# A change to a kernel

A Trainium2 kernel in raw Bass. Each change is traced through the code before it is run; then its result is given, and at the end why.

## The inputs

From the reference program:

~~~python
kernel_name = 'mk_sandwich_d1_jaxref_r4_b545b0'
~~~

The reference program's inputs, by name, type and shape:

~~~text
L0_attn_X: float32 [2, 2048, 512]
L0_attn_ln_w: float32 [512]
L0_attn_ln_b: float32 [512]
L0_attn_W_in: float32 [512, 1536]
L0_attn_b_in: float32 [1536]
L0_attn_W_out: float32 [512, 512]
L0_attn_b_out: float32 [512]
L0_ffn_gate_w: float32 [512, 8]
L0_ffn_w1: float32 [8, 512, 256]
L0_ffn_b1: float32 [8, 256]
L0_ffn_w2: float32 [8, 256, 512]
L0_ffn_b2: float32 [8, 512]
L0_ffn_shared_w1: float32 [512, 512]
L0_ffn_shared_b1: float32 [512]
L0_ffn_shared_w2: float32 [512, 512]
L0_ffn_shared_b2: float32 [512]
~~~

## The kernel

This version passes the check below. Parts that the changes do not touch are left out, as marked.

~~~python
from contextlib import ExitStack
import numpy as np
import concourse.bass as bass
from concourse import mybir
P = 128
F32 = mybir.dt.float32
F32R = mybir.dt.float32r
U32 = mybir.dt.uint32
I32 = mybir.dt.int32
AX = mybir.AxisListType
ALU = mybir.AluOpType
ACT = mybir.ActivationFunctionType
EPS = 1e-5
THETA = 10000.0
KB = 1024
EARLY = (1, 3, 5, 6, 7)
def sandwich_kernel(nc, X, ln_w, ln_b, W_in, b_in, W_out, b_out, gate_w, w1, b1, w2, b2,
                    sw1, sb1, sw2, sb2, b_q, rope_tok, rope_feat, identity, before, bias_parts,
                    out):
    B, S, D = X.shape
    E, _, H = w1.shape
    SH = sw1.shape[1]
    N = B * S
    KD, KH, KS = D // P, H // P, SH // P
    GT = 4
    G = GT * P
    NG = N // G
    GB = NG // B
    NT = N // P
    R = P
    NRT = 2 * NT + E
    PRE = NRT - 2
    NX = 4
# ... lines 34 to 63 stand in the diff
            t = nc.alloc_sbuf_tensor_at(name, shape, dt, offset=base + kept[0])
            n = 4
            for s in shape[1:]:
                n *= s
            kept[0] += (n + 31) // 32 * 32
            assert kept[0] <= int(207.8 * KB), kept[0]
            return t
        def sem(name):
# ... lines 72 to 77 stand in the diff
        half, ones = keep("half", [P, 8]), keep("ones", [P, 1])
        bst, mv = keep("bst", [P, GT, 6]), keep("mv", [P, NG, GT, 2])
        vp, rs, nm = keep("vp", [P, 2, GT]), keep("rs", [P, NG, 2, GT]), keep("nm", [P, NG, GT])
        ssq, rn = [keep(f"ssq{i}", [P, 1]) for i in range(2)], [keep(f"rn{i}", [P, 1]) for i in range(2)]
        acol = keep("acol", [P, B, KD])
        zst, zmv = keep("zst", [P, GT, 6]), keep("zmv", [P, GT, 2])
        zv, zr, znm = keep("zv", [P, GT]), keep("zr", [P, GT]), keep("znm", [P, NG, GT])
# ... lines 85 to 98 stand in the diff
        h_lo = [at(f"h_lo{i}", 56 + 16 * i, [P, KD, G], F32R) for i in range(2)]
        xg = [at(f"xg{i}", 80 + 8 * i, [P, GT, D]) for i in range(2)]
# ... lines 101 to 122 left out
        lgt = at("lgt", 104, [P, G])
        gwp = at("gwp", 106, [P, KD, P], F32R)
        n_hi, n_lo = at("n_hi", 160, [P, KD, G], F32R), at("n_lo", 168, [P, KD, G], F32R)
# ... lines 126 to 134 stand in the diff
        hot_q = [at(f"hot_q{i}", 135 + HT * P * 4 / KB * i, [P, HT, P], F32R) for i in range(2)]
        hot_a = [at(f"hot_a{i}", 139 + HT * NRT * 4 / KB * i, [P, HT, NRT], F32R) for i in range(2)]
        zero_q, zero_a = at("zero_q", 141.25, [P, P], F32R), at("zero_a", 141.75, [P, 2 * IDW], F32R)
        at_f = at("at_f", 142.375, [P, NT, 2])
        tiles, tiles_to, base_e, one_e = (at(n, 142.625 + i / 32, [P, E]) for i, n in enumerate(
            ("tiles", "tiles_to", "base_e", "one_e")))
        a_f, q_f = (at(n, 142.75 + i / 4, [P, 2, NT]) for i, n in enumerate(("a_f", "q_f")))
        slot_i, a_i, q_i = (at(n, 143.25 + i / 4, [P, 2, NT], I32) for i, n in enumerate(("slot_i", "a_i", "q_i")))
        slot_f, owner_f = at("slot_f", 134, [P, 2, NT]), at("owner_f", 129, [P, NRT])
# ... lines 144 to 170 stand in the diff
        gl, sp_, o_ = bank[2], bank[3:5], bank[5:8]
        rank_ps, ids_ps = bank[2], bank[0]
        xt_ps, th_ps, h_ps, oe_ps = bank[0:2], (bank[2], bank[7]), bank[3:5], bank[5:7]
        def q_use(g, m):
            return KD * g + m + (1 if g > GB else 0)
# ... lines 176 to 190 left out
        f_use = {what: n for n, what in enumerate(f_order)}
        f_buf = {n: n % 2 for n in range(len(f_order))}
# ... lines 193 to 202 stand in the diff
        w_hi_done, w_split = sem("w_hi_done"), sem("w_split")
        o_raw_in, wo_hi_done, wo_split = sem("o_raw_in"), sem("wo_hi_done"), sem("wo_split")
# ... lines 205 to 214 left out
        q_full, q_free = sem("q_full"), sem("q_free")
# ... lines 216 to 223 left out
        x2_stored, n3_stored, f_stored = [sem(f"x2_stored{i}") for i in range(2)], sem("n3_stored"), [sem(f"f_stored{i}") for i in range(2)]
# ... lines 225 to 227 left out
        s_in, s_hi_done, s_split = [sem(f"s_in{i}") for i in range(2)], sem("s_hi_done"), sem("s_split")
        s_full, s_free, hs_hi_done, hs_split = sem("s_full"), sem("s_free"), sem("hs_hi_done"), sem("hs_split")
        step, marks_ready, counts_full, exp_ready, gap_ready = (
            sem("step"), sem("marks_ready"), sem("counts_full"), sem("exp_ready"), sem("gap_ready"))
# ... lines 232 to 235 left out
        row_in, may_gather = [sem(f"row_in{i}") for i in range(NX)], sem("may_gather")
        xt_full, xt_free, x_hi_done = sem("xt_full"), sem("xt_free"), sem("x_hi_done")
        hp_full, hp_free, hc_free = sem("hp_full"), sem("hp_free"), sem("hc_free")
# ... lines 239 to 253 stand in the diff
            chunks = [W_in[k * P:(k + 1) * P, (1 + c) * D:(2 + c) * D] for c in range(2) for k in range(KD)]
            chunks += [W_in[k * P:(k + 1) * P, 0:D] for k in range(KD)]
# ... lines 256 to 316 left out
            def load_s(i, lo):
                sp.dma_start(lo[:, :, :].rearrange("p k h -> p (k h)").bitcast(F32), ws_dram[i]).then_inc(s_in[i], 16)
            sp.wait_ge(q_stored[0], 16 * NG // 2)
            sp.wait_ge(q_full, q_use(NG - 2, KD - 1) + 1)
            load_q(0)
            sp.wait_ge(q_rotated, NG)
            sp.wait_ge(q_free, 2 + q_use(NG - 1, KD - 1) + 1)
# ... lines 324 to 326 left out
            sp.wait_ge(q_full, q_use(NG - 1, KD - 1) + 1)
# ... lines 328 to 330 left out
            def store_f(g, j):
                n = f_use[g, j]
                sp.wait_ge(o_free, 3 + o_use["o", g, j] + 1)
                sp.dma_start(f_tiles[GT * g + j], fo[f_buf[n]][:, :]).then_inc(f_stored[f_buf[n]], 16)
            for s in range(NG):
# ... lines 336 to 341 stand in the diff
                    store_f(g, 1)
                sp.wait_ge(x2_ready, GT * (s + 1))
                sp.dma_start(out_groups[s], z[s % 2][:, :, :]).then_inc(x2_stored[s % 2], 16)
# ... lines 345 to 352 left out
                sp.dma_start(n3_groups[s], n3[:, :, :]).then_inc(n3_stored, 16)
            def load_expert(e):
                for i in range(2):
# ... lines 356 to 361 stand in the diff
            load_expert(5)
            sp.wait_ge(n3_ready, GT * NG)
            sp.dma_start(n3_groups[s], n3[:, :, :]).then_inc(n3_stored, 16)
# ... lines 365 to 372 left out
            sp.wait_ge(s_full, h_use(7, KS - 1) + 1)
# ... lines 374 to 378 left out
            sp.wait_ge(f_stored[1], 16 * sum(b == 1 for b in f_buf.values()))
            sp.wait_ge(t2_full, t2_use(s, KD) + 1)
            load_expert(6)
            store_f(7, 2)
# ... lines 383 to 425 stand in the diff
                c, k = (n // KD, n % KD)
# ... lines 427 to 430 left out
                dst = wkv_hi[:, c, k, :] if c < 2 else wq_hi[:, k, :]
                act.activation(dst, stage[n][:, :], ACT.Copy).then_inc(w_hi_done, 1)
            def front_split(f, u):
                for k in range(KD):
# ... lines 435 to 438 left out
                    act.activation(hb[k % 2][:, :], tp[k % 2][:, :], ACT.Identity, bias=lnb[:, k:k + 1],
                                   scale=lnw[:, k:k + 1]).then_inc(tp_free, 1)
                    if k == 0 and f >= 2:
                        act.wait_ge(q_full, q_use(f - 2, KD - 1) + 1)
# ... lines 443 to 494 left out
            def first_norm(g, js):
                act.wait_ge(nm_ready, g + 1)
                act.wait_ge(x_in[g % 2], 16 * (NG // 2 + g // 2 + 1))
                for j in js:
                    if g >= 1:
                        act.wait_ge(o_free, 3 + o_use["y", g - 1, j] + 1)
                    act.activation(n1[:, j, :], xg[g % 2][:, j, :], ACT.Identity, bias=nm[:, g, j:j + 1],
                                   scale=rs[:, g, 1, j:j + 1]).then_inc(n1_raw, 1)
# ... lines 503 to 516 left out
            def norm_x2(g):
# ... lines 518 to 521 left out
                for j in range(GT):
                    act.activation(n3[:, j, :], z[g % 2][:, j, :], ACT.Identity, bias=xnm[:, j:j + 1],
                                   scale=xr_[:, j:j + 1]).then_inc(n3_ready, 1)
# ... lines 525 to 543 left out
            for s in range(NG):
# ... lines 545 to 556 left out
                what, g = fill.get(s, (None, None))
# ... lines 558 to 579 left out
            act.activation(gd[:, :], gd[:, :], ACT.Exp).then_inc(exp_ready, 1)
# ... lines 581 to 585 left out
            def x_hi_part(i, u):
                act.wait_ge(xt_full, i + 1)
                act.activation(x_hi[u][:, :], xt_ps[u][:, :], ACT.Copy).then_inc(x_hi_done, 1)
            def gelu_e(i, u):
                act.wait_ge(hc_free, i + 1)
                act.activation(hg[u][:, :], hc[u][:, :], ACT.Gelu).then_inc(hp_free, 1)
# ... lines 592 to 607 stand in the diff
                if n >= 2:
                    act.wait_ge(hc_split, n - 1)
                act.activation(hsc[m % 2][:, :], sp_[m % 2][:, :], ACT.Gelu, bias=sb1c[:, m:m + 1]).then_inc(sc_free, 1)
                if m == 0 and i > 0:
                    act.wait_ge(fc_full, GT * i)
                act.wait_ge(sc_free, 2 + n + 1)
                act.activation(hc_hi[:, m, :], hsc[m % 2][:, :], ACT.Copy).then_inc(hc_hi_done, 1)
# ... lines 615 to 654 stand in the diff
            def done(ins):
                count[0] += 1
                ins.then_inc(step, 1)
                dve.wait_ge(step, count[0])
            def bc(ap, shape):
                return ap.to_broadcast(shape)
            def by_expert(ap):
                return bc(ap.rearrange("p (e o) -> p e o", o=1), [P, E, NT])
            def lo_part(n):
                c, k = (n // KD, n % KD)
                hi, lo = (wkv_hi[:, c, k, :], wkv_lo[:, c, k, :]) if c < 2 else (wq_hi[:, k, :], wq_lo[:, k, :])
                dve.wait_ge(w_hi_done, n + 1)
                dve.tensor_tensor(lo, stage[n][:, :], hi.bitcast(F32), ALU.subtract).then_inc(w_split, 1)
# ... lines 668 to 836 left out
            def f_out(g, j):
                n, o = f_use[g, j], o_use["o", g, j]
                u = f_buf[n]
                before_it = sum(f_buf[i] == u for i in range(n))
                if before_it:
                    dve.wait_ge(f_stored[u], 16 * before_it)
# ... lines 843 to 848 stand in the diff
                z_tile(s, 1)
# ... lines 850 to 871 left out
            def expert_lo(es):
                for e in es:
                    for i in range(2):
                        dve.wait_ge(we_hi_done, 2 * w_order.index(e) + i + 1)
                        lo = we[:, e, 2 * i + 1, :]
# ... lines 877 to 929 left out
            done(dve.tensor_tensor(owner_cmp[:, :, :], bc(iota_a[:, :].rearrange("p (a o) -> p a o", o=1), [P, NRT, E]),
                                   bc(tiles_to[:, :].rearrange("p (o e) -> p o e", o=1), [P, NRT, E]), ALU.is_ge))
# ... lines 932 to 937 stand in the diff
            def per_tile(x, w):
                return bc(x.rearrange("p (o w) -> p o w", o=1), [P, HT, w])
            dve.sem_inc(hot_used, 2)
            for b in range(2 * NT // HT):
# ... lines 942 to 949 left out
                if b in (4, 7, 10, 13):
# ... lines 951 to 970 stand in the diff
            def x_lo_part(i, u):
# ... lines 972 to 974 left out
            def h_out(i, u, e):
# ... lines 976 to 979 left out
                dve.tensor_tensor(hc[u][:, :], h_ps[u][:, 0:H], row, ALU.add).then_inc(hc_free, 1)
# ... lines 981 to 984 left out
            def o_out(i, u, e):
                if i >= NRO:
                    dve.wait_ge(r_stored[i % NRO], 16 * (i // NRO))
                dve.wait_ge(oe_full, i + 1)
# ... lines 989 to 1007 left out
            def nc_lo_parts(i):
                for k in range(KD):
                    dve.wait_ge(nc_hi_done, KD * i + k + 1)
                    dve.tensor_tensor(nc_lo[:, k, :], tp[k % 2][:, :], nc_hi[:, k, :].bitcast(F32), ALU.subtract)\
                       .then_inc(tc_free, 1)
            def hc_lo_part(i, m):
# ... lines 1014 to 1075 stand in the diff
            def front_rs(f):
                pool.wait_ge(var_ready, f + 1)
                pool.tensor_tensor(rs[:, f, :, :], vp[:, :, :], half[:, 0:2 * GT].rearrange("p (c t) -> p c t", c=2),
                                   ALU.pow).then_inc(rs_ready, 1)
# ... lines 1080 to 1085 left out
            def rnorm(g, j):
                pool.wait_ge(ssq_ready, GT * g + j + 1)
                pool.tensor_tensor(rn[j % 2][:, :], ssq[j % 2][:, :], half[:, 0:1], ALU.pow).then_inc(rn_ready, 1)
# ... lines 1089 to 1147 left out
            def split_s(i, hi, lo):
                for h in range(2):
                    pool.wait_ge(s_hi_done, 2 * (1 - i) + h + 1)
# ... lines 1151 to 1156 left out
            for s in range(NG):
# ... lines 1158 to 1163 left out
                if s == 0:
                    split_s(1, s2_hi, s2_lo)
# ... lines 1166 to 1208 stand in the diff
                for j in range(GT):
                    last = pe.transpose(dst[:, j * P:(j + 1) * P], src[:, j, k * P:(k + 1) * P], ident[:, :])
                return last
# ... lines 1212 to 1217 left out
            def turn(f):
                pe.wait_ge(h_normed, f + 1)
                for k in range(KD):
                    n = KD * f + k
                    pe.wait_ge(tp_free, n + 1)
                    transposes(tp[n % 2], hn, k).then_inc(tp_full, 1)
# ... lines 1224 to 1305 left out
            def shared_h(g, m):
# ... lines 1307 to 1312 left out
                dst = sp_[n % 2][:, :]
# ... lines 1314 to 1325 left out
            for s in range(NG):
# ... lines 1327 to 1334 left out
                what, g = fill.get(s, (None, None))
# ... lines 1336 to 1396 left out
            def o_of(i, u, e):
# ... lines 1398 to 1404 left out
                last.then_inc(oe_full, 1)
# ... lines 1406 to 1420 left out
                o_of(i - 1, 1 - u, e_before)
            h_turn(PRE, PRE % 2)
            o_of(PRE, PRE % 2, e)
            def late_turn(i):
                pe.wait_ge(n3c_in[i % 2], 16 * (i // 2 + 1))
                for k in range(KD):
                    pe.wait_ge(tc_free, KD * i + k + 1)
                    transposes(tp[k % 2], n3c[i % 2], k).then_inc(tc_full, 1)
            def late_h(i):
                pe.wait_ge(tc_free, 2 + KD * (i + 1))
                for m in range(KS):
                    n = KS * i + m
                    pe.wait_ge(sc_free, n + 1)
# ... lines 1434 to 1439 left out
            def late_o(i):
                pe.wait_ge(hc_split, KS * (i + 1))
                for j in range(GT):
                    n = GT * i + j
                    pe.wait_ge(fc_free, n + 1)
                    c = slice(j * P, (j + 1) * P)
                    product(oe_ps[n % 2][:, :], lambda k: hc_hi[:, k, c], lambda k: hc_lo[:, k, c],
                            lambda k: c2_hi[:, k, :], lambda k: c2_lo[:, k, :]).then_inc(fc_full, 1)
            pe.wait_ge(xt_free, NRT)
# ... lines 1449 to 1470 left out
def kernel(**inputs):
# ... lines 1472 to 1475 left out
    Bn, S, D = a["L0_attn_X"].shape
# ... lines 1477 to 1491 left out
    E = a["L0_ffn_b2"].shape[0]
# ... lines 1493 to 1504 left out
~~~

## The check

Each version is built for the chip and then run in the instruction-level simulator with its race detector on. The run must end, and the outputs must be finite and agree with the reference within bounds. A version can fail by a data race, a semaphore race, a deadlock, NaN or inf, wrong values, a read of memory that it has not written, or a refusal by the build. The simulator fills memory that was never written with NaN and refuses most reads of bytes that still belong to an earlier tile.

## Change 1, to the kernel above

~~~diff
--- before.py
+++ after.py
@@ -34,30 +34,31 @@
     HT = 4
     NRO = 3
     IDW = NRT + 8
+    NW = D + 2
     assert D == 4 * P and G == 512 and SH == D and H == 2 * P and E == 8 and NG == 8 and GB == 4
     LATE = tuple(g for g in range(NG) if g not in EARLY)
     def grouped(ap):
         return ap.rearrange("(g t p) d -> g p t d", p=P, t=GT)
     x_groups = grouped(X.rearrange("b s d -> (b s) d"))
     out_groups = grouped(out.rearrange("b s d -> (b s) d"))
+    out_tiles = out.rearrange("b s d -> (b s) d").rearrange("(t p) d -> t p d", p=P)
     def dram(name, shape):
         return nc.dram_tensor(name, shape, F32, kind="Internal").ap()
-    n3_dram, f_dram = dram("n3_scratch", (N, D)), dram("f_scratch", (N, D))
+    n3_dram, f_dram = dram("n3_scratch", (N, NW)), dram("f_scratch", (N + 4 * P, D))
     q_dram = dram("q_scratch", (NG, P, KD * G))
-    r_dram = dram("routed_scratch", (2 * N + NRT, D))
-    r_groups = [grouped(r_dram[c * N:(c + 1) * N, :]) for c in range(2)]
     we_dram = dram("expert_scratch", (E, 2, P, KD * H))
     ws_dram = dram("shared_scratch", (2, P, KD * SH))
     b2_dram = dram("b2_scratch", (E, D))
-    n3_groups = grouped(n3_dram)
-    f_tiles = f_dram.rearrange("(t p) d -> t p d", p=P)
-    f_groups = grouped(f_dram)
+    n3_groups = grouped(n3_dram[:, 0:D])
+    gates_out = n3_dram[:, D:NW].rearrange("(t p) c -> p t c", p=P)
+    f_tiles = f_dram[0:N, :].rearrange("(t p) d -> t p d", p=P)
+    f_groups = grouped(f_dram[0:N, :])
     tok_groups = grouped(rope_tok)
     feat_groups = rope_feat.rearrange("c p (g t) -> g p c t", t=G)
     ctx = ExitStack()
     with ctx:
         base = (nc.sbuf_base + 31) // 32 * 32
-        kept = [200 * KB]
+        kept = [int(200.125 * KB)]
         def at(name, kb, shape, dt=F32):
             return nc.alloc_sbuf_tensor_at(name, shape, dt, offset=base + int(kb * KB))
         def keep(name, shape, dt=F32):
@@ -72,6 +73,7 @@
             return ctx.enter_context(nc.semaphore(name))
         bank = [ctx.enter_context(nc.psum_tensor(f"bank{i}", [P, 512], F32)) for i in range(8)]
         ident = keep("ident", [P, P])
+        upper_at = kept[0]
         upper, ones_f = keep("upper", [P, P]), keep("ones_f", [P, P])
         pick = keep("pick", [P, E])
         lnw, lnb, bq, sb1c = (keep(n, [P, KD]) for n in ("lnw", "lnb", "bq", "sb1c"))
@@ -85,14 +87,22 @@
         xst, xmv = keep("xst", [P, GT, 6]), keep("xmv", [P, GT, 2])
         xv, xr_, xnm = keep("xv", [P, GT]), keep("xr_", [P, GT]), keep("xnm", [P, GT])
         gw = keep("gw", [P, KD, E])
+        lg_at = kept[0]
         lg = keep("lg", [P, GT, E])
         mx, mi = keep("mx", [P, GT, 8]), keep("mi", [P, GT, 8], U32)
+        tops_at = kept[0]
         tops, top_at = keep("tops", [P, NT, 2]), keep("top_at", [P, NT, 2], U32)
-        picked = keep("picked", [P, 2, NT])
+        picked = keep("picked", [P, NT, 2])
         owner, ids, dst = keep("owner", [P, NRT], I32), keep("ids", [P, NRT], U32), keep("dst", [P, NRT], U32)
-        iota_e, iota_a, iota_q = keep("iota_e", [P, E]), keep("iota_a", [P, NRT]), keep("iota_q", [P, P])
+        iota_e, iota_a = keep("iota_e", [P, E]), keep("iota_a", [P, NRT])
+        iota_q_at = kept[0]
+        iota_q = keep("iota_q", [P, P])
         iota_c, token = keep("iota_c", [P, NT]), keep("token", [P, NT])
         gd = keep("gd", [P, NT])
+        spare = nc.alloc_sbuf_tensor_at("spare", [P, NRT], F32, offset=base + upper_at)
+        second = nc.alloc_sbuf_tensor_at("second", [P, NRT], F32, offset=base + lg_at)
+        gate_of = nc.alloc_sbuf_tensor_at("gate_of", [P, NRT], F32, offset=base + tops_at)
+        prior = nc.alloc_sbuf_tensor_at("prior", [P, NRT], I32, offset=base + iota_q_at)
         wkv_hi, wkv_lo = at("wkv_hi", 0, [P, 2, KD, D], F32R), at("wkv_lo", 16, [P, 2, KD, D], F32R)
         wq_hi, wq_lo = at("wq_hi", 32, [P, KD, D], F32R), at("wq_lo", 40, [P, KD, D], F32R)
         h_hi = [at(f"h_hi{i}", 48 + 16 * i, [P, KD, G], F32R) for i in range(2)]
@@ -126,9 +136,10 @@
         s1_hi, s1_lo = at("s1_hi", 112, [P, KD, SH], F32R), at("s1_lo", 120, [P, KD, SH], F32R)
         s2_hi, s2_lo = at("s2_hi", 144, [P, KS, D], F32R), at("s2_lo", 152, [P, KS, D], F32R)
         NHS = 3
-        hs = [at(f"hs{i}", 176 + 2 * i, [P, G]) for i in range(NHS)]
-        hs_hi, hs_lo = at("hs_hi", 182, [P, KS, G], F32R), at("hs_lo", 190, [P, KS, G], F32R)
-        fo = [at("fo0", 198, [P, D]), at("fo1", 110, [P, D])]
+        hs = [at(f"hs{i}", 176.125 + 2 * i, [P, G]) for i in range(NHS)]
+        hs_hi, hs_lo = at("hs_hi", 182.125, [P, KS, G], F32R), at("hs_lo", 190.125, [P, KS, G], F32R)
+        fo = [at("fo0", 198.125, [P, D]), at("fo1", 110, [P, D])]
+        zero_d = at("zero_d", 72, [P, D])
         m1, m2, ms, upto, total, slot, mk = (at(n, 128 + i, [P, E, NT]) for i, n in enumerate(
             ("m1", "m2", "ms", "upto", "total", "slot", "mk")))
         owner_cmp = at("owner_cmp", 130, [P, NRT, E])
@@ -144,27 +155,24 @@
         id_c, id_sum, id_add = at("id_c", 128, [P, 2, NRT]), at("id_sum", 128.5625, [P, NRT]), at("id_add", 129.5, [P, NRT])
         we = at("we", 0, [P, E, 4, KD * H], F32R)
         b2b = at("b2b", 144, [P, E, D])
-        xr = [at(f"xr{i}", 160 + 2 * i, [P, D]) for i in range(NX)]
-        b1b = at("b1b", 168, [P, E, H])
-        x_hi, x_lo = ([at(f"{n}{i}", kb_ + 2 * i, [P, D], F32R) for i in range(2)] for n, kb_ in (("x_hi", 176), ("x_lo", 180)))
-        hg = [at(f"hg{i}", 184 + i, [P, H]) for i in range(2)]
-        hc = [at(f"hc{i}", 186 + i, [P, H]) for i in range(2)]
-        g_hi, g_lo = ([at(f"{n}{i}", kb_ + i, [P, H], F32R) for i in range(2)] for n, kb_ in (("g_hi", 188), ("g_lo", 190)))
-        ro = [at(f"ro{i}", 192 + 2 * i, [P, D]) for i in range(NRO)]
-        NR = 3
-        r1, r2 = ([at(f"{n}_{i}", kb_ + 8 * i, [P, GT, D]) for i in range(NR)] for n, kb_ in (("r1", 0), ("r2", 24)))
-        fsh = [at(f"fsh{i}", 48 + 8 * i, [P, GT, D]) for i in range(2)]
-        n3c = [at(f"n3c{i}", 64 + 8 * i, [P, GT, D]) for i in range(2)]
+        xr = [at(f"xr{i}", 160 + 2.03125 * i, [P, NW]) for i in range(NX)]
+        b1b = at("b1b", 168.125, [P, E, H])
+        x_hi, x_lo = ([at(f"{n}{i}", kb_ + 2 * i, [P, D], F32R) for i in range(2)] for n, kb_ in (("x_hi", 176.125), ("x_lo", 180.125)))
+        hg = [at(f"hg{i}", 184.125 + i, [P, H]) for i in range(2)]
+        hc = [at(f"hc{i}", 186.125 + i, [P, H]) for i in range(2)]
+        g_hi, g_lo = ([at(f"{n}{i}", kb_ + i, [P, H], F32R) for i in range(2)] for n, kb_ in (("g_hi", 188.125), ("g_lo", 190.125)))
+        ro = [at(f"ro{i}", 192.125 + 2 * i, [P, D]) for i in range(NRO)]
+        f = [at(f"f{g}", 8 * g, [P, GT, D]) for g in range(NG)]
+        n3c = [at(f"n3c{i}", kb_, [P, GT, D]) for i, kb_ in enumerate((128, 64, 72))]
         nc_hi, nc_lo = at("nc_hi", 80, [P, KD, G], F32R), at("nc_lo", 88, [P, KD, G], F32R)
         c1_hi, c1_lo = at("c1_hi", 96, [P, KD, SH], F32R), at("c1_lo", 104, [P, KD, SH], F32R)
         c2_hi, c2_lo = at("c2_hi", 112, [P, KS, D], F32R), at("c2_lo", 120, [P, KS, D], F32R)
-        c_raw = [at(f"c_raw{i}", 128 + 8 * i, [P, KD, SH]) for i in range(2)]
+        c_raw = [at(f"c_raw{i}", kb_, [P, KD, SH]) for i, kb_ in enumerate((136, 164))]
         hsc = [at(f"hsc{i}", 144 + 2 * i, [P, G]) for i in range(2)]
         hc_hi, hc_lo = at("hc_hi", 148, [P, KS, G], F32R), at("hc_lo", 156, [P, KS, G], F32R)
-        f = [at(f"f{i}", 164 + 8 * i, [P, GT, D]) for i in range(2)]
-        y = [at(f"y{i}", 180 + 8 * i, [P, GT, D]) for i in range(2)]
-        fst, fmv = at("fst", 196, [P, GT, 6]), at("fmv", 196.25, [P, GT, 2])
-        fv, fr, fnm = (at(n, 196.5 + i / 32, [P, GT]) for i, n in enumerate(("fv", "fr", "fnm")))
+        fst, fmv = at("fst", 192.125, [P, NT, 6]), at("fmv", 193, [P, NT, 2])
+        fr, fnm = at("fr", 193.25, [P, NT]), at("fnm", 193.5, [P, NT])
+        fv = at("fv", 193.75, [P, NT])
         tp = bank[0:2]
         NB_KV = 4
         kv_ps, q_ps = bank[2:6], bank[6:8]
@@ -193,10 +201,32 @@
         f_buf[len(f_order) - 1] = 0
         def h_use(g, m):
             return KS * h_order.index(g) + m
+        assert len(LATE) == 3
+        e_tiles = [(g, j) for g in EARLY for j in range(GT)]
+        places = [(what, i, m) for i in range(len(LATE)) for what in ("h", "o") for m in range(GT)]
+        def beside(counts):
+            upto = [sum(counts[:n]) for n in range(len(counts) + 1)]
+            assert upto[-1] == len(e_tiles)
+            return {what: e_tiles[upto[n]:upto[n + 1]] for n, what in enumerate(places)}
+        measured = beside((0, 0, 0, 2, 1, 1, 1, 1, 2, 2, 2, 2, 0, 0, 0, 0, 2, 2, 1, 1, 0, 0, 0, 0))
+        normed_in = beside((0, 0, 0, 0, 0, 0, 1, 1, 1, 1, 1, 1, 2, 2, 1, 1, 0, 1, 1, 1, 2, 2, 1, 0))
+        runs = {(what, i, m): [[(LATE[i], m)]] * (what == "o") + [[(g, c) for c in range(GT)] for g, j in measured[what, i, m]
+                                                                  if j == GT - 1] for what, i, m in places}
+        fv_order = [run for what in places for run in runs[what]]
+        fv_use = {run[0]: n for n, run in enumerate(fv_order)}
+        fnm_order = [tile for run in fv_order for tile in run]
+        fnm_use = {tile: n for n, tile in enumerate(fnm_order)}
+        y_of, tile_before = {}, []
+        for what, i, m in places:
+            y_of[what, i, m] = tile_before + normed_in[what, i, m]
+            tile_before = [(LATE[i], m)] if what == "o" else []
+        y_order = [tile for what in places for tile in y_of[what]] + tile_before
+        y_use = {tile: n for n, tile in enumerate(y_order)}
+        f_loads = (EARLY[0], LATE[0], EARLY[1], EARLY[2], LATE[1], EARLY[3], LATE[2], EARLY[4])
         w_order = (3, 4, 0, 5, 1, 2, 7, 6)
         front_in, consts_in, late_in, rows_in = sem("front_in"), sem("consts_in"), sem("late_in"), sem("rows_in")
         consts_set, iotas_set = sem("consts_set"), sem("iotas_set")
-        HALF_SET, ONES_SET, PICK_SET, GATE_ZERO, ZEROS_SET = range(1, 6)
+        HALF_SET, ONES_SET, PICK_SET, GATE_ZERO, F_ZERO, ZEROS_SET = range(1, 7)
         x_in = [sem(f"x_in{i}") for i in range(2)]
         rt_in, rf_in = [sem(f"rt_in{i}") for i in range(2)], [sem(f"rf_in{i}") for i in range(2)]
         raw_in = [sem(f"raw_in{i}") for i in range(KD + 2)]
@@ -239,15 +269,15 @@
         th_full, th_free, g_hi_done = sem("th_full"), sem("th_free"), sem("g_hi_done")
         oe_full, oe_free = sem("oe_full"), sem("oe_free")
         r_stored, dst_ready = [sem(f"r_stored{i}") for i in range(NRO)], sem("dst_ready")
+        zero_stored, gates_ready, gates_stored = sem("zero_stored"), sem("gates_ready"), sem("gates_stored")
+        gate_ready, r_gated, r_landed = sem("gate_ready"), sem("r_gated"), sem("r_landed")
         c_split = sem("c_split")
-        n3c_in, fsh_in = ([sem(f"{n}{i}") for i in range(2)] for n in ("n3c_in", "fsh_in"))
-        got = [sem(f"got{i}") for i in range(NR)]
+        n3c_in, f_in = [sem(f"n3c_in{i}") for i in range(len(LATE))], [sem(f"f_in{i}") for i in range(NG // 2)]
         tc_full, tc_free, nc_hi_done = sem("tc_full"), sem("tc_free"), sem("nc_hi_done")
         sc_full, sc_free, hc_hi_done, hc_split = sem("sc_full"), sem("sc_free"), sem("hc_hi_done"), sem("hc_split")
-        fc_full, fc_free, f_done = sem("fc_full"), sem("fc_free"), sem("f_done")
-        fv_ready, fr_ready, fnm_ready, y_normed = (
-            sem(n) for n in ("fv_ready", "fr_ready", "fnm_ready", "y_normed"))
-        stored = [sem(f"stored{i}") for i in range(2)]
+        fc_full, fc_free = sem("fc_full"), sem("fc_free")
+        fv_ready, fr_ready, fnm_ready = sem("fv_ready"), sem("fr_ready"), sem("fnm_ready")
+        y_normed, stored = sem("y_normed"), sem("stored")
         block = ctx.enter_context(nc.Block())
         @block.sync
         def _(sp):
@@ -336,6 +366,13 @@
                 if s + 2 < NG:
                     sp.wait_ge(o_full, o_use["y", s, GT - 1] + 1)
                     load_q(s + 2)
+                if s == 2:
+                    sp.wait_ge(consts_set, F_ZERO)
+                    for g in LATE:
+                        sp.dma_start(f_groups[g], zero_d[:, :].rearrange("p (o d) -> p o d", o=1).to_broadcast([P, GT, D]))\
+                          .then_inc(zero_stored, 16)
+                    sp.dma_start(f_dram[N:N + 4 * P, :].rearrange("(t p) d -> p t d", p=P),
+                                 zero_d[:, :].rearrange("p (o d) -> p o d", o=1).to_broadcast([P, 4, D])).then_inc(zero_stored, 16)
                 late = [fill[s][1]] if s in fill and fill[s][0] == "o" else []
                 for g in late:
                     store_f(g, 0)
@@ -356,6 +393,7 @@
                     sp.dma_start(we[:, e, 2 * i + 1, :].bitcast(F32), we_dram[e, i]).then_inc(we_in[e], 16)
             s = NG - 1
             sp.wait_ge(we_copied, 16 * 2 * E)
+            sp.wait_ge(zero_stored, 16 * (len(LATE) + 1))
             load_expert(3)
             load_expert(4)
             load_expert(0)
@@ -383,43 +421,30 @@
             store_f(7, 3)
             sp.wait_ge(o_full, NO)
             sp.wait_ge(b2_stored, 16)
+            sp.wait_ge(f_stored[0], 16 * sum(b == 0 for b in f_buf.values()))
             sp.dma_start(b2b[:, :, :].rearrange("p e d -> p (e d)"), b2_dram.rearrange("e d -> (e d)").partition_broadcast(P))\
               .then_inc(bias_in[1], 16)
+            sp.wait_ge(gates_ready, 1)
+            sp.dma_start(gates_out, picked[:, :, :]).then_inc(gates_stored, 16)
+            def load_n3(i):
+                sp.dma_start(n3c[i][:, :, :], n3_groups[LATE[i]]).then_inc(n3c_in[i], 16)
+            def load_c(i):
+                sp.dma_start(c_raw[i][:, :, :].rearrange("p k h -> p (k h)"), ws_dram[i]).then_inc(s_in[i], 16)
             sp.wait_ge(dst_ready, 1)
-            for i in range(2):
-                sp.dma_start(c_raw[i][:, :, :].rearrange("p k h -> p (k h)"), ws_dram[i]).then_inc(s_in[i], 16)
-            sp.wait_ge(f_stored[0], 16 * sum(b == 0 for b in f_buf.values()))
-            def load_n3(i):
-                g = LATE[i]
-                sp.dma_start(n3c[i % 2][:, :, :], n3_groups[g]).then_inc(n3c_in[i % 2], 16)
-            def load_f(i):
-                sp.dma_start(fsh[i % 2][:, :, :], f_groups[EARLY[i]]).then_inc(fsh_in[i % 2], 16)
-            def load_r(g):
-                for c, r in ((0, r1), (1, r2)):
-                    sp.dma_start(r[g % NR][:, :, :], r_groups[c][g]).then_inc(got[g % NR], 16)
-            sp.wait_ge(oe_full, NRT - 1)
             load_n3(0)
-            load_f(0)
-            for u in range(NRO):
-                sp.wait_ge(r_stored[u], 16 * len(range(u, NRT - 1, NRO)))
-            load_r(0)
-            load_r(1)
-            load_n3(1)
-            load_f(1)
-            load_r(2)
-            for g in range(NG):
-                for i in range(2, len(LATE)):
-                    if LATE[i - 2] == g:
-                        sp.wait_ge(tc_full, KD * (i - 1))
-                        load_n3(i)
-                sp.wait_ge(f_done, GT * (g + 1))
-                if g + NR < NG:
-                    load_r(g + NR)
-                for i in range(2, len(EARLY)):
-                    if EARLY[i - 2] == g:
-                        load_f(i)
-            sp.wait_ge(stored[0], 16 * NG // 2)
-            sp.wait_ge(stored[1], 16 * NG // 2)
+            load_c(0)
+            for i in range(NRT - 1):
+                sp.wait_ge(r_stored[i % NRO], 16 * (i // NRO + 1))
+                sp.sem_inc(r_landed, 1)
+                if i == NRT - 4:
+                    sp.wait_ge(oe_full, NRT - 1)
+                    load_c(1)
+                    load_n3(1)
+            for n, g in enumerate(f_loads):
+                sp.dma_start(f[g][:, :, :], f_groups[g]).then_inc(f_in[n // 2], 16)
+                if n == 0:
+                    load_n3(2)
+            sp.wait_ge(stored, 16 * NT)
         @block.scalar
         def _(act):
             def hi_part(n):
@@ -592,16 +617,32 @@
             def g_hi_part(i, u):
                 act.wait_ge(th_full, i + 1)
                 act.activation(g_hi[u][:, :], th_ps[u][:, 0:H], ACT.Copy).then_inc(g_hi_done, 1)
+            def gate_row(i):
+                act.wait_ge(row_in[i % NX], 16 * (i // NX + 1))
+                act.wait_ge(dst_ready, 1)
+                act.activation(gate_of[:, i:i + 1], xr[i % NX][:, D + 1:D + 2], ACT.Identity, bias=xr[i % NX][:, D:D + 1],
+                               scale=second[:, i:i + 1]).then_inc(gate_ready, 1)
+            def scale_row(i):
+                act.wait_ge(oe_free, 2 + i + 1)
+                act.wait_ge(gate_ready, i + 1)
+                act.activation(ro[i % NRO][:, :], ro[i % NRO][:, :], ACT.Copy, scale=gate_of[:, i:i + 1]).then_inc(r_gated, 1)
             act.wait_ge(o_full, NO)
             x_hi_part(0, 0)
             x_hi_part(1, 1)
             gelu_e(0, 0)
+            gate_row(0)
+            gate_row(1)
             for i in range(1, PRE + 1):
                 u = i % 2
                 g_hi_part(i - 1, 1 - u)
                 x_hi_part(i + 1, 1 - u)
+                if i + 1 <= PRE:
+                    gate_row(i + 1)
+                if i >= 2:
+                    scale_row(i - 2)
                 gelu_e(i, u)
             g_hi_part(PRE, PRE % 2)
+            scale_row(PRE - 1)
             def gelu_c(i, m):
                 n = KS * i + m
                 act.wait_ge(sc_full, n + 1)
@@ -615,40 +656,33 @@
             def nc_hi_part(i, k):
                 act.wait_ge(tc_full, KD * i + k + 1)
                 act.activation(nc_hi[:, k, :], tp[k % 2][:, :], ACT.Copy).then_inc(nc_hi_done, 1)
-            def normed(g, js):
-                act.wait_ge(fnm_ready, g + 1)
-                if g >= 2:
-                    act.wait_ge(stored[g % 2], 16 * (g // 2))
-                for j in js:
-                    act.activation(y[g % 2][:, j, :], f[g % 2][:, j, :], ACT.Identity, bias=fnm[:, j:j + 1],
-                                   scale=fr[:, j:j + 1]).then_inc(y_normed, 1)
+            def normed(g, j):
+                t = GT * g + j
+                act.wait_ge(fnm_ready, fnm_use[g, j] + 1)
+                act.activation(f[g][:, j, :], f[g][:, j, :], ACT.Identity, bias=fnm[:, t:t + 1],
+                               scale=fr[:, t:t + 1]).then_inc(y_normed, 1)
             act.sem_inc(sc_free, 2)
             act.wait_ge(oe_full, NRT - 1)
-            act.wait_ge(oe_free, 2 + NRT - 1)
-            for i, hi in enumerate((c1_hi, c2_hi)):
-                act.wait_ge(s_in[i], 32)
-                for h in range(2):
-                    s = slice(2 * h, 2 * h + 2)
-                    act.activation(hi[:, s, :], c_raw[i][:, s, :], ACT.Copy).then_inc(s_hi_done, 1)
+            act.wait_ge(s_in[0], 32)
+            for h in range(2):
+                s = slice(2 * h, 2 * h + 2)
+                act.activation(c1_hi[:, s, :], c_raw[0][:, s, :], ACT.Copy).then_inc(s_hi_done, 1)
             for k in range(KD):
                 nc_hi_part(0, k)
-            for g in range(NG):
-                if g in LATE:
-                    i = LATE.index(g)
-                    gelu_c(i, 0)
-                    gelu_c(i, 1)
-                    if g > 0:
-                        normed(g - 1, (0, 1))
-                    gelu_c(i, 2)
-                    gelu_c(i, 3)
-                    if i + 1 < len(LATE):
-                        for k in range(KD):
-                            nc_hi_part(i + 1, k)
-                    if g > 0:
-                        normed(g - 1, (2, 3))
-                elif g > 0:
-                    normed(g - 1, range(GT))
-            normed(NG - 1, range(GT))
+            scale_row(PRE)
+            act.wait_ge(s_in[1], 32)
+            for h in range(2):
+                s = slice(2 * h, 2 * h + 2)
+                act.activation(c2_hi[:, s, :], c_raw[1][:, s, :], ACT.Copy).then_inc(s_hi_done, 1)
+            for what, i, m in places:
+                if what == "h":
+                    gelu_c(i, m)
+                for g, j in y_of[what, i, m]:
+                    normed(g, j)
+                if what == "h" and m == KS - 1 and i + 1 < len(LATE):
+                    for k in range(KD):
+                        nc_hi_part(i + 1, k)
+            normed(*y_order[-1])
         @block.vector
         def _(dve):
             count = [0]
@@ -843,6 +877,9 @@
                 dve.wait_ge(o_full, o + 1)
                 dve.tensor_copy(fo[u][:, :], o_[o % 3][:, :]).then_inc(o_free, 1)
             for s in range(NG):
+                if s == 1:
+                    dve.wait_ge(q_full, q_use(NG - 1, KD - 1) + 1)
+                    dve.memset(zero_d[:, :], 0.0).then_inc(consts_set, 1)
                 what, g = fill.get(s, (None, None))
                 fills = {"h": lambda m: hs_lo_part(g, m), "o": lambda j: f_out(g, j), None: lambda m: None}[what]
                 z_tile(s, 0)
@@ -932,6 +969,13 @@
             done(dve.tensor_reduce(owner_f[:, :], owner_cmp[:, :, :], AX.X, ALU.add))
             dve.tensor_scalar(owner[:, :], owner_f[:, :], float(E - 1), None, ALU.min).then_inc(owner_ready, 1)
             hs_lo_part(7, 3)
+            g1, g2 = id_c[:, 0, 0:NT], id_c[:, 1, 0:NT]
+            dve.wait_ge(exp_ready, 1)
+            done(dve.tensor_scalar(g2, gd[:, :], 1.0, None, ALU.add))
+            done(dve.reciprocal(g1, g2))
+            done(dve.tensor_tensor(g2, gd[:, :], g1, ALU.mult))
+            dve.tensor_copy(picked[:, :, 0], g1)
+            dve.tensor_tensor(picked[:, :, 1], g2, g1, ALU.subtract).then_inc(gates_ready, 1)
             expert_lo((5, 1, 2))
             def along(x, w):
                 return bc(x.rearrange("p (t o) -> p t o", o=1), [P, HT, w])
@@ -951,20 +995,18 @@
                     f_out(7, (b - 4) // 3)
                 if b == 9:
                     expert_lo((7, 6))
-            g1, g2 = picked[:, 0, :], picked[:, 1, :]
-            dve.wait_ge(exp_ready, 1)
-            done(dve.tensor_scalar(g2, gd[:, :], 1.0, None, ALU.add))
-            done(dve.reciprocal(g1, g2))
-            done(dve.tensor_tensor(g2, gd[:, :], g1, ALU.mult))
             dve.wait_ge(ids_full, 1)
             done(dve.tensor_copy(id_c[:, :, :], ids_ps[:, 0:2 * IDW].rearrange("p (c a) -> p c a", c=2)[:, :, 0:NRT]))
             done(dve.tensor_tensor(id_sum[:, :], id_c[:, 0, :], id_c[:, 1, :], ALU.add))
             dve.tensor_scalar(ids[:, :], id_sum[:, :], -1.0, 0.0, ALU.add, ALU.max).then_inc(ids_ready, 1)
-            done(dve.tensor_scalar(id_add[:, :], iota_a[:, :], float(2 * N + 1), None, ALU.add))
-            dve.scalar_tensor_tensor(id_add[:, :], id_sum[:, :], 0.0, id_add[:, :], ALU.is_equal, ALU.mult)
-            done(dve.tensor_scalar(id_c[:, 1, :], id_c[:, 1, :], 0.0, float(N), ALU.is_gt, ALU.mult))
-            done(dve.tensor_tensor(id_add[:, :], id_add[:, :], id_c[:, 1, :], ALU.add))
-            dve.scalar_tensor_tensor(dst[:, :], id_sum[:, :], -1.0, id_add[:, :], ALU.add, ALU.add).then_inc(dst_ready, 1)
+            dve.tensor_scalar(second[:, :], id_c[:, 1, :], 0.0, None, ALU.is_gt)
+            dve.wait_ge(iotas_set, 6)
+            done(dve.scalar_tensor_tensor(id_add[:, :], id_sum[:, :], 0.0, spare[:, :], ALU.is_equal, ALU.mult))
+            dve.scalar_tensor_tensor(dst[:, :], id_sum[:, :], -1.0, id_add[:, :], ALU.add, ALU.add)
+            done(dve.tensor_tensor(owner_cmp[:, :, :], owner_cmp[:, :, :],
+                                   bc(tiles[:, :].rearrange("p (o e) -> p o e", o=1), [P, NRT, E]), ALU.mult))
+            done(dve.tensor_reduce(owner_f[:, :], owner_cmp[:, :, :], AX.X, ALU.add))
+            dve.tensor_scalar(prior[:, :], owner_f[:, :], 1.0, None, ALU.add).then_inc(dst_ready, 1)
             def expert(i):
                 return dve.value_load(owner[0:1, i:i + 1], min_val=0, max_val=E - 1)
             dve.wait_ge(owner_ready, 1)
@@ -1014,62 +1056,60 @@
                 dve.wait_ge(hc_hi_done, KS * i + m + 1)
                 dve.tensor_tensor(hc_lo[:, m, :], hsc[m % 2][:, :], hc_hi[:, m, :].bitcast(F32), ALU.subtract)\
                    .then_inc(hc_split, 1)
-            def sums(g):
-                u = g % 2
-                dve.wait_ge(got[g % NR], 16 * 2 * (g // NR + 1))
-                if g >= 2:
-                    dve.wait_ge(y_normed, GT * (g - 1))
-                if g in EARLY:
-                    i = EARLY.index(g)
-                    dve.wait_ge(fsh_in[i % 2], 16 * (i // 2 + 1))
-                for j in range(GT):
-                    t = GT * g + j
-                    if g in EARLY:
-                        base_f = fsh[i % 2][:, j, :]
-                    else:
-                        n = GT * LATE.index(g) + j
-                        dve.wait_ge(fc_full, n + 1)
-                        base_f = bank[5 + n % 2][:, :]
-                    first = dve.scalar_tensor_tensor(f[u][:, j, :], r1[g % NR][:, j, :], picked[:, 0, t:t + 1], base_f,
-                                                     ALU.mult, ALU.add)
-                    if g in EARLY:
-                        done(first)
-                    else:
-                        first.then_inc(fc_free, 1)
-                        dve.wait_ge(fc_free, 2 + n + 1)
-                    dve.scalar_tensor_tensor(f[u][:, j, :], r2[g % NR][:, j, :], picked[:, 1, t:t + 1], f[u][:, j, :],
-                                             ALU.mult, ALU.add).then_inc(f_done, 1)
-                    dve.wait_ge(f_done, t + 1)
-                    last = dve.bn_stats(fst[:, j, :], f[u][:, j, :])
+            def variances(run):
+                (g, j), n = run[0], len(run)
+                t = GT * g + j
+                for i in range(n):
+                    last = dve.bn_aggr(fmv[:, t + i, :], fst[:, t + i, :])
                 done(last)
-                for j in range(GT):
-                    last = dve.bn_aggr(fmv[:, j, :], fst[:, j, :])
-                done(last)
-                dve.tensor_scalar(fv[:, :], fmv[:, :, 1], EPS, None, ALU.add).then_inc(fv_ready, 1)
-            def shift(g):
-                dve.wait_ge(fr_ready, g + 1)
-                if g >= 1:
-                    dve.wait_ge(y_normed, GT * g)
-                done(dve.scalar_tensor_tensor(fnm[:, :], fmv[:, :, 0], -1.0, fr[:, :], ALU.mult, ALU.mult))
-                dve.tensor_tensor(fnm[:, :], fnm[:, :], znm[:, g, :], ALU.add).then_inc(fnm_ready, 1)
+                dve.tensor_scalar(fv[:, t:t + n], fmv[:, t:t + n, 1], EPS, None, ALU.add).then_inc(fv_ready, 1)
+            def shifts(run):
+                (g, j), n = run[0], len(run)
+                t = GT * g + j
+                dve.wait_ge(fr_ready, fv_use[g, j] + 1)
+                done(dve.scalar_tensor_tensor(fnm[:, t:t + n], fmv[:, t:t + n, 0], -1.0, fr[:, t:t + n], ALU.mult, ALU.mult))
+                dve.tensor_tensor(fnm[:, t:t + n], fnm[:, t:t + n], znm[:, g, j:j + n], ALU.add).then_inc(fnm_ready, n)
+            def early_tile(g, j):
+                if j == 0:
+                    dve.wait_ge(f_in[f_loads.index(g) // 2], 32)
+                last = dve.bn_stats(fst[:, GT * g + j, :], f[g][:, j, :])
+                if j == GT - 1:
+                    done(last)
+                    variances([(g, c) for c in range(GT)])
+            def late_tile(i, j):
+                g, n = LATE[i], GT * i + j
+                dve.wait_ge(f_in[f_loads.index(g) // 2], 32)
+                dve.wait_ge(fc_full, n + 1)
+                dve.tensor_tensor(f[g][:, j, :], bank[5 + n % 2][:, :], f[g][:, j, :], ALU.add).then_inc(fc_free, 1)
+                dve.wait_ge(fc_free, 2 + n + 1)
+                done(dve.bn_stats(fst[:, GT * g + j, :], f[g][:, j, :]))
+                variances([(g, j)])
             dve.sem_inc(tc_free, 2)
             dve.sem_inc(fc_free, 2)
-            for i, (raw, hi, lo) in enumerate(((c_raw[0], c1_hi, c1_lo), (c_raw[1], c2_hi, c2_lo))):
-                for h in range(2):
-                    s = slice(2 * h, 2 * h + 2)
-                    dve.wait_ge(s_hi_done, 2 * 2 + 2 * i + h + 1)
-                    dve.tensor_tensor(lo[:, s, :], raw[:, s, :], hi[:, s, :].bitcast(F32), ALU.subtract).then_inc(c_split, 1)
-                if i == 0:
-                    nc_lo_parts(0)
-            for g in range(NG):
-                if g in LATE:
-                    i = LATE.index(g)
-                    for m in range(KS):
-                        hc_lo_part(i, m)
-                    if i + 1 < len(LATE):
-                        nc_lo_parts(i + 1)
-                sums(g)
-                shift(g)
+            for h in range(2):
+                s = slice(2 * h, 2 * h + 2)
+                dve.wait_ge(s_hi_done, 2 * 2 + h + 1)
+                dve.tensor_tensor(c1_lo[:, s, :], c_raw[0][:, s, :], c1_hi[:, s, :].bitcast(F32), ALU.subtract).then_inc(c_split, 1)
+            nc_lo_parts(0)
+            for h in range(2):
+                s = slice(2 * h, 2 * h + 2)
+                dve.wait_ge(s_hi_done, 3 * 2 + h + 1)
+                dve.tensor_tensor(c2_lo[:, s, :], c_raw[1][:, s, :], c2_hi[:, s, :].bitcast(F32), ALU.subtract).then_inc(c_split, 1)
+            waiting = []
+            for what, i, m in places:
+                if what == "h":
+                    hc_lo_part(i, m)
+                else:
+                    late_tile(i, m)
+                for run in waiting:
+                    shifts(run)
+                waiting = runs[what, i, m]
+                for g, j in measured[what, i, m]:
+                    early_tile(g, j)
+                if what == "h" and m == KS - 1 and i + 1 < len(LATE):
+                    nc_lo_parts(i + 1)
+            for run in waiting:
+                shifts(run)
         @block.gpsimd
         def _(pool):
             small = dict(allow_small_or_imprecise_dtypes=True)
@@ -1166,43 +1206,57 @@
                 x2_rsqrt(s)
                 if s == 0:
                     split_s(0, s1_hi, s1_lo)
+            pool.wait_ge(counts_full, 1)
+            pool.iota(spare[:, :], [[0, NRT // 4], [P, 4]], base=N + 1, channel_multiplier=1, **small).then_inc(iotas_set, 1)
             pool.wait_ge(ids_ready, 1)
             pool.wait_ge(n3_stored, 16 * NG)
+            pool.wait_ge(gates_stored, 16)
+            pool.sem_inc(r_landed, 1)
             def gather(i, u):
                 pool.sem_inc(may_gather, 1)
                 pool.indirect_dma_start(xr[u][:, :], None, n3_dram,
                                         bass.IndirectOffsetOnAxis(ids[:, i:i + 1], 0)).then_inc(row_in[u], 16)
             def scatter(i):
-                pool.wait_ge(oe_free, 2 + i + 1)
+                pool.wait_ge(r_gated, i + 1)
+                before_it = pool.value_load(prior[0:1, i:i + 1], min_val=1, max_val=NRT)
+                pool.wait_ge(r_landed, before_it)
                 pool.sem_inc(may_gather, 1)
-                pool.indirect_dma_start(r_dram, bass.IndirectOffsetOnAxis(dst[:, i:i + 1], 0), ro[i % NRO][:, :], None)\
-                    .then_inc(r_stored[i % NRO], 16)
+                pool.indirect_dma_start(f_dram, bass.IndirectOffsetOnAxis(dst[:, i:i + 1], 0), ro[i % NRO][:, :], None,
+                                        compute_op=ALU.add).then_inc(r_stored[i % NRO], 16)
             for i in range(NX):
                 gather(i, i)
             pool.wait_ge(dst_ready, 1)
+            for u in range(2):
+                pool.wait_ge(f_stored[u], 16 * sum(b == u for b in f_buf.values()))
             for i in range(NRT - 1):
                 if i + NX < NRT:
                     pool.wait_ge(xt_full, i + 1)
+                    pool.wait_ge(gate_ready, i + 1)
                     gather(i + NX, i % NX)
                 if i >= 3:
                     scatter(i - 3)
             for i in range(NRT - 4, NRT - 1):
                 scatter(i)
-            def finish(g):
-                u = g % 2
-                pool.wait_ge(fv_ready, g + 1)
-                pool.wait_ge(y_normed, GT * g)
-                pool.tensor_tensor(fr[:, :], fv[:, :], half[:, 0:GT], ALU.pow).then_inc(fr_ready, 1)
-            def add_to_out(g):
-                u = g % 2
-                pool.wait_ge(y_normed, GT * (g + 1))
-                pool.sem_inc(may_gather, 1)
-                pool.dma_start(out_groups[g], y[u][:, :, :], accum_op=ALU.add).then_inc(stored[u], 16)
             pool.wait_ge(x2_stored[0], 16 * NG // 2)
             pool.wait_ge(x2_stored[1], 16 * NG // 2)
-            for g in range(NG):
-                finish(g)
-                add_to_out(g)
+            def roots(run):
+                (g, j), n = run[0], len(run)
+                t = GT * g + j
+                pool.wait_ge(fv_ready, fv_use[g, j] + 1)
+                pool.tensor_tensor(fr[:, t:t + n], fv[:, t:t + n], half[:, 0:n], ALU.pow).then_inc(fr_ready, 1)
+            def add_to_out(g, j):
+                pool.wait_ge(y_normed, y_use[g, j] + 1)
+                pool.sem_inc(may_gather, 1)
+                pool.dma_start(out_tiles[GT * g + j], f[g][:, j, :], accum_op=ALU.add).then_inc(stored, 16)
+            normed_before = []
+            for what in places:
+                for run in runs[what]:
+                    roots(run)
+                for g, j in normed_before:
+                    add_to_out(g, j)
+                normed_before = y_of[what]
+            for g, j in normed_before + y_order[-1:]:
+                add_to_out(g, j)
         @block.tensor
         def _(pe):
             def transposes(dst, src, k):
~~~

### Trace

Step 1. The diff in order.
- Shapes and DRAM: `NW = D + 2`. n3_scratch is widened to NW columns, f_scratch gains 4*P rows, `r_dram` goes, and `gates_out`, `out_tiles` are new.
- Kept space starts at 200.125 KB. `picked` becomes [P, NT, 2]. The aliases `spare`, `second`, `gate_of`, `prior` sit over `upper`, `lg`/`mx`/`mi`, `tops`/`top_at`, `iota_q`.
- hs, hs_hi, hs_lo and fo0 shift by 0.125 KB; `zero_d` is at 72.
- Expert buffers shift, and `xr` gets NW columns. `f` becomes eight tiles at 0..64, `n3c` three tiles (128, 64, 72), `c_raw` sits at 136 and 164, and fst, fmv, fr, fnm, fv are per token tile.
- Schedule tables `places`, `measured`, `normed_in`, `fv_use`, `y_use` and `f_loads` are added, plus `F_ZERO`.
- Semaphores: `zero_stored`, `gates_ready`, `gates_stored`, `gate_ready`, `r_gated`, `r_landed`, one `n3c_in` per late group, `f_in`; `got`, `fsh_in`, `f_done` go.
- SP: zero stores at s == 2, the gates store, new late loads, and `r_landed` increments.
- ACT: `gate_row`, `scale_row`, in-place `normed`, walk over `places`.
- DVE: `zero_d` memset, gates computed earlier, `second`, `dst`, `prior`, and tile-wise measuring.
- Pool: `spare` iota, accumulating scatter into `f_dram`, tile-wise add to out.
- PE: the `@block.tensor` header and `def transposes` appear only as context.

Step 2. Kept bytes. Start 204928. ident, upper, ones_f 1536; pick and four small ones 160; half, ones 64; bst, mv, vp, rs, nm 768; ssq, rn 128; acol 32; zst to znm 320; xst to xnm 224; gw, lg, mx, mi 512; tops, top_at, picked 768; owner, ids, dst 864; iota_e, iota_a, iota_q 832; iota_c, token, gd 384. The sum is 6592, and the end is 211520. The limit is int(207.8*1024) = 212787, so the assertion holds. `spare` takes 288 of `upper`'s 512 bytes, `prior` 288 of `iota_q`'s 512.

Step 3. Expert buffers. xr rows take 2056 bytes at a pitch of 2080, so four end at 168.125, where `b1b` begins; it ends at 176.125, where x_hi0 begins. ro ends at 198.125, where fo0 begins, and fo0 ends at 200.125. No overlap appears inside this phase.

Step 4. Does `zero_d` overwrite live data? It lies in h_lo1 (72..80). `dve.wait_ge(q_full, q_use(NG - 1, KD - 1) + 1)` means 32, after the last q product. Its readers are the four zero DMAs, and `sp.wait_ge(zero_stored, 16 * (len(LATE) + 1))` comes before `load_expert(3)` and `load_expert(4)`, the latter for the expert whose share of `we` is 64..80. Occupants named in left-out lines cannot be checked. Among the printed ones it is safe.

Step 5. Scatter rows. A real slot gives id_sum - 1 = token. An empty one gives -1 + N + 1 + p + 128*(i % 4), from N to N + 511, inside N + 4*P rows. Rows are unique within a tile. Could tiles i and i+4 accumulate at once on the same spare rows? `o_out(i+3)` waits for `r_stored` of tile i, `o_out(i+4)` follows it on DVE, and `scale_row(i+4)` and the scatter follow that. The two are ordered.

Step 6. A token's two rows lie in tiles of two experts. The Trainium skill's DMA page warns that an accumulate holds nothing between its read and its write, so the first must have landed. `prior` is 1 plus the tiles of finished experts, since `owner_cmp` (130..132.25, not overwritten by id_c, id_sum, id_add or owner_f) is multiplied by `tiles`. Pool adds 1 to `r_landed` and SP adds 1 per landed tile in order. Tile 0 waits for 1. A tile of an expert that begins at tile 30 waits for 31, so tiles 0..29 have landed. A tail tile 70 waits for at most 71, which SP reaches after tile 69. SP's first increment needs scatter 0, which follows Pool's own increment. This closes without a cycle or a semaphore race.

Step 7. Gates. `gate_of` = (g2 - g1)*second + g1. Columns D and D+1 carry g1 and g2 - g1, stored before `pool.wait_ge(gates_stored, 16)`. `gather(i + NX)` now also waits `gate_ready` at i + 1, so xr is not overwritten before ACT reads it. Whether ACT can reach the exp before DVE's moved `exp_ready` wait depends on left-out lines.

Step 8. `load_c(1)` at 164..172 covers parts of xr1..xr3 and b1b. SP waits `oe_full` 71. The last product needs `g_hi_part(PRE)`, which on ACT follows `gate_row(70)` and `x_hi_part(71)`, so those reads are over. `scale_row(PRE)` on ACT sits behind `nc_hi_part(0, k)`, which needs n3c[0] and c_raw[0], both loaded after `dst_ready` without any wait on tile 70. No cycle there.

Step 9. Late loads against their reader. SP now has `sp.dma_start(n3c[i][:, :, :], n3_groups[LATE[i]]).then_inc(n3c_in[i], 16)` for i = 0, 1, 2, once each. EARLY is (1, 3, 5, 6, 7), so LATE is (0, 2, 4) with three groups. The final counts are n3c_in[0] = 16, n3c_in[1] = 16, n3c_in[2] = 16. PE's reader is in printed code that no hunk touches:
`pe.wait_ge(n3c_in[i % 2], 16 * (i // 2 + 1))` and `transposes(tp[k % 2], n3c[i % 2], k)`.
- i = 0: n3c_in[0] >= 16, met.
- i = 1: n3c_in[1] >= 16, met.
- i = 2: n3c_in[0] >= 32. The old `load_n3(2)` raised n3c_in[0] a second time; the new one raises n3c_in[2].
Could another line raise n3c_in[0]? The name is defined anew in the diff, and its only increment is in `load_n3`, whose old definition is removed. Nothing closes this.

Step 10. Is `late_turn(2)` called? Its calls are left out, but ACT needs it. At ("h", 1, 3), `nc_hi_part(2, k)` waits `tc_full` at KD*2 + k + 1 = 9, and only `late_turn` is printed raising `tc_full`. Without turn 2, ACT stops there; with it, PE stops at the wait for 32. DVE then stops in `nc_lo_parts(2)`, Pool on `y_normed`, and SP on `stored` at 16 * NT. The wait fails on every schedule.

Step 11. Anything earlier? `load_n3(0)` no longer waits behind all experts, and it reads columns 0:D while the gates store writes D:NW; these bytes are disjoint. Group 0's n3 store is probably covered by the single n3 buffer's reuse, whose wait is left out. fst and fmv overlap ro0, but they are written after `f_in`, which follows every landed scatter. f tiles load after `oe_full` 71. No certain fault precedes the late phase.

Step 12. Weighing. The stale `late_turn` is certain: a count of 32 is asked of a semaphore that ends at 16. The unseen order around exp and the group 0 read are only possible faults. The forecast is a hang in the third late group.

Verdict before the run: it deadlocks (chance of passing: 4 in 100).

### Result

The version deadlocked.

~~~text
DeadlockException: Deadlock detected!
simulate(): machine quiescent with 22 timeline(s) still parked — deadlock:
  core 0 I-19670: parked on SemWait { wait: SyncWait { sync_type: semaphore, id: 234, ant_name: Some("n3c_in0"), wait_mode: sem_ge_imm, wait_value: Some(32), wait_reg: None }, receive_overhead_ns: 12 }
  core 0 I-19849: parked on SemWait { wait: SyncWait { sync_type: semaphore, id: 254, ant_name: Some("stored"), wait_mode: sem_ge_imm, wait_value: Some(512), wait_reg: None }, receive_overhead_ns: 0 }
  core 0 I-2335: parked on SemWait { wait: SyncWait { sync_type: semaphore, id: 241, ant_name: Some("tc_full"), wait_mode: sem_ge_imm, wait_value: Some(9), wait_reg: None }, receive_overhead_ns: 8 }
[cut]
~~~

## Trying a fix

Step 9 found this. Timeline I-19670 waits for 32 on `n3c_in0`, which ends at 16; I-2335 waits for `tc_full` at 9 and I-19849 for `stored` at 512, as step 10 foresaw. The message is cut there. `late_turn` must index by `i`, tile and semaphore alike.

~~~diff
--- before.py
+++ after.py
@@ -1477,8 +1477,8 @@
             o_of(PRE, PRE % 2, e)
             def late_turn(i):
-                pe.wait_ge(n3c_in[i % 2], 16 * (i // 2 + 1))
+                pe.wait_ge(n3c_in[i], 16)
                 for k in range(KD):
                     pe.wait_ge(tc_free, KD * i + k + 1)
-                    transposes(tp[k % 2], n3c[i % 2], k).then_inc(tc_full, 1)
+                    transposes(tp[k % 2], n3c[i], k).then_inc(tc_full, 1)
             def late_h(i):
                 pe.wait_ge(tc_free, 2 + KD * (i + 1))
~~~

Each late group now waits for the one load that raises its own semaphore to 16 and transposes the tile which that load fills, so turn 2 reads `n3c[2]`. No count or space total changes. The tables for `y_use` and `fnm_use` put every shift no later than the place that needs it, so the walk should end. The remaining risk is a race or wrong value in the last late group, which the deadlock hid. Chance of passing: 85 in 100.

The patched version passed the check.

The run confirms the repair: the third late group waits on its own semaphore and reads its own buffer, and the walk over `places` ends with outputs within bounds. No race or wrong value showed, so the risk named in the forecast did not arise; the patched version was not run on a chip. The patch cures the fault and gives up no part of the change. Neither line was tested alone.

## Why change 1 failed

The deciding rule comes from the code's own counts: a wait can be met only if the increments of its semaphore can reach its value. Before the change, `load_n3` used `n3c_in[i % 2]` and `n3c[i % 2]`, so its third load brought the first semaphore to 32, as PE's lines expected.

The second edit is also needed: with the wait alone corrected, turn 2 would transpose `n3c[0]`, group 0's rows, in place of group 4's (not run).

A chip would hang too: the Trainium skill's page on debugging hangs names unsatisfiable semaphore waits as a cause of kernel hangs.

The trace in hindsight. The forecast was right, by the real cause. Steps 9 and 10 decided it. Two side statements are false. In step 4 the wait value is 33, not 32: `q_use(7, 3)` is 4 * 7 + 3 + 1 = 32, because g = 7 is above GB = 4, and the line adds 1. In step 10 Pool stops on `fv_ready`, not on `y_normed`: at `("o", 1, 0)` it calls `roots` for the late tile (2, 0) before any further `add_to_out`, and DVE, parked in `nc_lo_parts(2)`, never measures that tile. Neither changes the forecast.

The kept sum of 6592 bytes, the end at 211520 and the scatter order through `r_stored` recount correctly. Step 10 noted that the call of `late_turn(2)` is left out; the parked wait shows that it is made.

Step 4 for unprinted occupants of the `zero_d` range, step 7 for the exp order and step 11 for group 0's n3 store rested on left-out lines. The patched version keeps all three arrangements and passed, which settles them for the simulator only.

To carry over. When a change replaces a rotating buffer and its semaphore by one per use, check every reader on every engine for the old index and the old count, and compare each wait with the total its semaphore can now reach.
